# A change to a kernel

A Trainium2 kernel in raw Bass. Each change is traced through the code before it is run; then its result is given, and at the end why.

## The inputs

From the reference program:

~~~python
kernel_name = 'mk_vit_tower_d1_tok_img1024_r4_467c8d'
~~~

The reference program's inputs, by name, type and shape:

~~~text
x: float32 [64, 3, 224, 224]
L0_tok_W: float32 [256, 768]
L0_tok_b: float32 [256]
L0_attn_Wq: float32 [256, 256]
L0_attn_Wk: float32 [256, 256]
L0_attn_Wv: float32 [256, 256]
L0_attn_Wu: float32 [256, 256]
L0_attn_Wo: float32 [256, 256]
L0_ffn_input_patterns: float32 [2048, 256]
L0_ffn_process_input_weights: float32 [1024, 2048]
L0_ffn_process_values: float32 [1024, 128]
L0_ffn_output_input_weights: float32 [2048, 128]
L0_ffn_output_patterns: float32 [2048, 256]
~~~

## The kernel

This version passes the check below. Parts that the changes do not touch are left out, as marked.

~~~python
from contextlib import ExitStack
import numpy as np
import concourse.bass as bass
from concourse import mybir
F32 = mybir.dt.float32
F32R = mybir.dt.float32r
I32 = mybir.dt.int32
I16 = mybir.dt.int16
BF16 = mybir.dt.bfloat16
ALU = mybir.AluOpType
ACT = mybir.ActivationFunctionType
AX = mybir.AxisListType
P = 128
# ... lines 14 to 18 left out
KEY_ROUNDS = 8
PAIR = 2
def passes(a_hi, a_lo, b_hi, b_lo):
    return ((a_hi, b_hi), (a_hi, b_lo), (a_lo, b_hi))
def view(ap):
    return ap.bitcast(F32)
class Shapes:
    def __init__(self, x, tok_w, wq, patterns, process_w, process_v, output_w):
        self.images, self.chans, self.height, self.width = x.shape
        self.dim, patch_dim = tok_w.shape
        self.patch = 16
        assert patch_dim == self.chans * self.patch ** 2
        self.rows = self.height // self.patch
        self.cols = self.width // self.patch
# ... lines 33 to 35 left out
        self.head = 16
        self.halves = self.dim // P
        self.ksubs = 2 * self.chans
        self.n_in = patterns.shape[0]
        self.in_tiles = self.n_in // P
# ... lines 41 to 46 left out
class Weights:
    def __init__(self, nc, kept, ctx, s):
        def sb(name, shape, dt):
            return ctx.enter_context(nc.sbuf_tensor(name, shape, dt))
        self.ident = kept.enter_context(nc.sbuf_tensor("ident", [P, P], F32))
        self.acts = kept.enter_context(nc.sbuf_tensor("acts", [P, s.images * s.in_tiles], F32))
        self.head_mask = sb("head_mask", [P, P], F32)
        self.bias = sb("bias", [P, s.halves], F32)
        self.tok = [sb(f"tok_w_{x}", [P, s.ksubs, s.dim], F32R) for x in ("hi", "lo")]
        self.qkvu = [sb(f"qkvu_w_{x}", [P, s.halves, 4 * s.dim], F32R) for x in ("hi", "lo")]
        self.wo = [sb(f"wo_w_{x}", [P, s.halves, s.dim], F32R) for x in ("hi", "lo")]
        self.pat = [sb(f"pat_w_{x}", [P, s.halves, s.n_in], F32R) for x in ("hi", "lo")]
# ... lines 59 to 196 stand in the diff
        def sem(name):
            return ctx.enter_context(nc.semaphore(name))
        T, D, T2 = s.tile, s.dim, s.ptok
        HALF_W = s.cols // 2
        CHANS, QUARTER = s.chans, Pixels.QUARTER
        FFN_BANKS = 4
        FFN = s.in_tiles
# ... lines 204 to 219 stand in the diff
        gelu_sum = sb("gelu_sum", [P, 2, PAIR * FFN])
        stats = sb("stats", [T, 2 * PAIR, 6])
        moments = sb("moments", [T, 2, 2 * PAIR, 2])
        rstd = sb("rstd", [T, 2, 2 * PAIR])
# ... lines 224 to 227 left out
        head_sq = sb("head_sq", [T, PAIR, 2 * HEADS])
        newton = sb("newton", [T, PAIR, 2 * HEADS])
        NEWTON_STEPS = 11
        head_scale = sb("head_scale", [T, PAIR, 2 * HEADS])
# ... lines 232 to 237 stand in the diff
        x2_turned, ffn_done = sem("x2_turned"), sem("ffn_done")
        patch_high, h_t_made, h_copied, q_made = sem("patch_high"), sem("h_t_made"), sem("h_copied"), sem("q_made")
        k_made, tanh_made, squares_made = sem("k_made"), sem("tanh_made"), sem("squares_made")
        g_high, x2_high, gelu_done = sem("g_high"), sem("x2_high"), sem("gelu_done")
        pixels_turned, newton_step, scale_made = sem("pixels_turned"), sem("newton_step"), sem("scale_made")
        patch_low, h_low, stats_made, moments_made = sem("patch_low"), sem("h_low"), sem("stats_made"), sem("moments_made")
        v_made, gate_made, kv_masked, head_sq_made = sem("v_made"), sem("gate_made"), sem("kv_masked"), sem("head_sq_made")
        heads_gated, g_made, g_low, h2_made = sem("heads_gated"), sem("g_made"), sem("g_low"), sem("h2_made")
# ... lines 246 to 254 stand in the diff
            return slice(at, at + T)
        def flat(ap):
            return ap.rearrange("p t d -> p (t d)")
        block = ctx.enter_context(nc.Block())
# ... lines 259 to 266 stand in the diff
        def run_pair(steps, i, j, before=True, after=True, later=True):
            for what, n in ORDER:
                if what not in steps:
                    continue
                if what in ("f", "keep"):
                    if before:
                        steps[what](2 * i + j - 1, (j + 1) % 2, n)
                elif what in "ob":
                    if later:
                        steps[what](2 * i + j + 2, j, n)
                elif what in ("tok", "turn_h"):
                    if j == 0:
                        steps[what](i, 1)
                    elif after:
                        steps[what](i + 1, 0)
# ... lines 282 to 295 stand in the diff
                for j in range(2):
                    run_pair(steps, i, j)
            for j in range(2):
                run_pair(steps, s.quads - 1, j, after=j == 0, later=False)
# ... lines 300 to 302 left out
        def since(eng, semaphore, value):
            if not isinstance(value, int) or value > 0:
                eng.wait_ge(semaphore, value)
        def apart(eng, semaphore, value, other=None, other_value=0):
            if other is not None:
                since(eng, other, other_value)
            eng.wait_ge(semaphore, value)
            eng.sem_inc(waited[eng.engine], 1)
        @block.sync
        def _(sp):
# ... lines 313 to 319 stand in the diff
                for n in range(PAIR):
                    at = p * PAIR + n
                    img = h2_dram[at:at + 1] if isinstance(i, int) else h2_dram[bass.ds(at, 1)]
# ... lines 323 to 328 stand in the diff
                for j in range(2):
                    load(2 * i + j + 4, j)
                    store(i, j)
            for i in (s.quads - 2, s.quads - 1):
                for j in range(2):
                    store(i, j)
            for j in range(2):
# ... lines 336 to 344 stand in the diff
                    else:
# ... lines 346 to 353 stand in the diff
            def turn_h(i, j):
                p = 2 * i + j
                pe.wait_ge(h_t_made, 2 * p + 2)
                for img in range(PAIR):
                    since(pe, h2_made, 2 * p - 1 + img)
                    for t in range(2):
                        for m in range(s.halves):
                            last = pe.transpose(gb[2 + img][0:T, t * D + m * P:t * D + (m + 1) * P],
                                                h_t[:, m, tok_cols(img, t)], w.ident[:])
                    last.then_inc(h_turned, 1)
# ... lines 364 to 374 left out
                    last.then_inc(q_done, 1)
            def kvu_proj(i, j, n):
                p = 2 * i + j
# ... lines 378 to 383 stand in the diff
                at = (1 + mat) * D
                for t in range(2):
                    n = 0
# ... lines 387 to 392 left out
            def kv_prod(i, j, _):
# ... lines 394 to 396 left out
                for img in range(PAIR):
                    for m in range(s.halves):
                        at = (img * s.halves + m) * P
# ... lines 400 to 403 left out
            def heads(i, j, _):
# ... lines 405 to 414 left out
            def turn_tokens(p, made, turned, banks, free):
                pe.wait_ge(made, 2 * p + 2)
                for m in range(s.halves):
# ... lines 418 to 423 left out
                    last.then_inc(turned, 1)
            def turn_g(i, j, _):
# ... lines 426 to 428 left out
            def wo(i, j, _):
                p = 2 * i + j
                pe.wait_ge(g_low, 2 * p + 2)
                for img in range(PAIR):
                    for t in range(2):
                        n = 0
                        for d in range(s.halves):
                            for a, b in passes(*g_ts, *w.wo):
                                last = pe.matmul(gb[TURN_H[img]][0:T, t * D:(t + 1) * D], a[:, d, tok_cols(img, t)],
                                                 b[:, d, :], start=n == 0, stop=n == 3 * s.halves - 1)
                                n += 1
                    last.then_inc(wo_done, 1)
# ... lines 441 to 446 stand in the diff
                    for a, b in passes(*w.pat, *x2_ts):
                        last = pe.matmul(fb[f % FFN_BANKS][:, 0:T2], a[:, d, f * P:(f + 1) * P], b[:, d, :],
                                         start=n == 0, stop=n == 3 * s.halves - 1)
# ... lines 450 to 466 stand in the diff
                for m in range(s.halves):
                    act.wait_ge(tok_done, 2 * p + m + 1)
                    act.activation(h_ts[0][:, m], gb[TOK[m]][:, 0:T2], ACT.Identity, bias=w.bias[:, m:m + 1])
                    act.activation(h_t[:, m], gb[TOK[m]][:, 0:T2], ACT.Identity,
                                   bias=w.bias[:, m:m + 1]).then_inc(h_t_made, 1)
            def copy_h(i, j):
                p = 2 * i + j
                since(act, h2_made, 2 * p)
                for img in range(PAIR):
                    act.wait_ge(h_turned, 2 * p + img + 1)
                    act.activation(flat(h[:, img]), gb[2 + img][0:T, :], ACT.Copy).then_inc(h_copied, 1)
            def q_relu(i, j, _):
                p = 2 * i + j
                since(act, heads_done, 2 * p)
                for m in range(s.halves):
                    act.wait_ge(q_done, 2 * p + m + 1)
                    act.activation(q_t[:, m], gb[m][:, 0:T2], ACT.Relu, scale=s.head ** -0.5).then_inc(q_made, 1)
            def k_relu_or_tanh(i, j, n):
                p = 2 * i + j
                img, mat = divmod(n, 3)
                if mat == 0:
                    since(act, kv_done, p)
                    act.wait_ge(kvu_done, 6 * p + n + 1)
                    act.activation(flat(k[:, img]), gb[(2, 1)[img]][0:T, :], ACT.Relu,
                                   scale=s.head ** -0.5).then_inc(k_made, 1)
# ... lines 492 to 508 left out
            def high(p, turned, used, per, banks, dst, made):
                since(act, used, per * p)
                for m in range(s.halves):
                    act.wait_ge(turned, 2 * p + m + 1)
                    act.activation(dst[:, m], gb[banks[m]][:, 0:T2], ACT.Copy).then_inc(made, 1)
            def gelu(p, par, f):
# ... lines 515 to 517 left out
                for img in range(PAIR):
                    cols = fb[f % FFN_BANKS][:, img * s.tokens:(img + 1) * s.tokens]
                    at = img * FFN + f
# ... lines 521 to 526 stand in the diff
                "turn_x": lambda i, j, _: high(2 * i + j, x2_turned, ffn_done, FFN, X2, x2_ts[0], x2_high),
# ... lines 528 to 537 stand in the diff
                for h in range(2):
                    last = dve.transpose(pixels[:, 2 * c + h],
                                         raw[:, slot, h].rearrange("p i w j -> p w i j"))
# ... lines 541 to 547 stand in the diff
                for m in range(s.halves):
                    dve.wait_ge(h_t_made, 2 * p + m + 1)
                    dve.tensor_tensor(h_ts[1][:, m], h_t[:, m], view(h_ts[0][:, m]), ALU.subtract).then_inc(h_low, 1)
# ... lines 551 to 555 left out
            def h_moments(i, j):
                p = 2 * i + j
                since(dve, rstd_made, p)
                since(dve, moments_made, 2 * p)
                for img in range(PAIR):
                    dve.wait_ge(h_copied, 2 * p + img + 1)
                    for t in range(2):
                        last = dve.bn_stats(stats[:, 2 * img + t], h[:, img, t])
                last.then_inc(stats_made, 1)
                aggregate(p, 0)
            def v_or_gate(i, j, n):
                p = 2 * i + j
                img, mat = divmod(n, 3)
                if mat == 1:
# ... lines 570 to 572 left out
                    dve.tensor_tensor(v[:, img], gb[(3, 2)[img]][0:T, :].rearrange("p (t d) -> p t d", t=2),
                                      rstd_sq[:, 2 * img:2 * img + 2].unsqueeze(2).to_broadcast([T, 2, D]),
                                      ALU.mult).then_inc(v_made, 1)
                if mat == 2:
                    dve.wait_ge(tanh_made, 2 * p + img + 1)
                    dve.scalar_tensor_tensor(flat(gate[:, img]), flat(gate[:, img]), 1.0, gb[(0, 3)[img]][0:T, :],
                                             ALU.add, ALU.mult).then_inc(gate_made, 1)
# ... lines 580 to 585 stand in the diff
                                  gb[1][:].rearrange("p (n d) -> p n d", n=n),
                                  w.head_mask[:].unsqueeze(1).to_broadcast([P, n, P]), ALU.mult).then_inc(kv_masked, 1)
            def head_scales(p):
                steps = 0
                x, y, xy = (t[:].rearrange("t i h -> t (i h)") for t in (head_sq, head_scale, newton))
                def after(instruction):
# ... lines 592 to 594 left out
                    dve.wait_ge(newton_step, NEWTON_STEPS * p + steps)
# ... lines 596 to 603 left out
                dve.tensor_tensor(by_tile, by_tile, rstd_sq_half[:].unsqueeze(2).to_broadcast([T, 2 * PAIR, HEADS]),
                                  ALU.mult).then_inc(scale_made, 1)
                assert steps == NEWTON_STEPS
            def norm_and_gate(i, j, _):
                p = 2 * i + j
                for img in range(PAIR):
                    dve.wait_ge(squares_made, 2 * p + img + 1)
                    dve.tensor_tensor(flat(gate[:, img]), gb[(2, 0)[img]][0:T, :], flat(gate[:, img]),
                                      ALU.mult).then_inc(heads_gated, 1)
                    dve.reduce_sum(head_sq[:, img], work[:, img].rearrange("p t (h d) -> p (t h) d", d=s.head),
                                   axis=AX.X).then_inc(head_sq_made, 1)
# ... lines 615 to 617 left out
                for img in range(PAIR):
                    dve.tensor_tensor(work[:, img].rearrange("p t (h d) -> p (t h) d", d=s.head),
                                      gate[:, img].rearrange("p t (h d) -> p (t h) d", d=s.head),
                                      head_scale[:, img].unsqueeze(2).to_broadcast([T, 2 * HEADS, s.head]),
                                      ALU.mult).then_inc(g_made, 1)
            def low(p, high_made, banks, dst, made):
                for m in range(s.halves):
                    dve.wait_ge(high_made, 2 * p + m + 1)
                    dve.tensor_tensor(dst[1][:, m], gb[banks[m]][:, 0:T2], view(dst[0][:, m]),
                                      ALU.subtract).then_inc(made, 1)
            def residual(i, j, _):
# ... lines 629 to 631 left out
                for img in range(PAIR):
                    dve.wait_ge(wo_done, 2 * p + img + 1)
                    dve.tensor_tensor(flat(h2[:, j, img]), flat(h[:, img]), gb[TURN_H[img]][0:T, :],
                                      ALU.add).then_inc(h2_made, 1)
# ... lines 636 to 649 left out
            def keep_sums(p, par, _):
                dve.wait_ge(gelu_done, FFN * (p + 1))
                imgs = slice(p * PAIR, (p + 1) * PAIR) if isinstance(p, int) else bass.ds(p * PAIR, PAIR)
# ... lines 653 to 658 stand in the diff
                "turn_x": lambda i, j, _: low(2 * i + j, x2_high, X2, x2_ts, x2_low),
            })
# ... lines 661 to 666 stand in the diff
                pool.tensor_scalar(rstd[:, which], moments[:, which, :, 1], LN_EPS, None,
                                   ALU.add).then_inc(pool_step, 1)
                pool.wait_ge(pool_step, STEPS * p + n)
                return pool.tensor_tensor(rstd[:, which], rstd[:, which], minus_half[:], ALU.pow)
            def rstd_of_h(i, j):
                p = 2 * i + j
                apart(pool, moments_made, 2 * p + 1, squares_made, 2 * p)
                power(p, 0, 2).then_inc(pool_step, 1)
                apart(pool, pool_step, STEPS * p + 3)
                pool.tensor_scalar(rstd_half[:], rstd[:, 0], 0.5, None, ALU.mult)
                pool.tensor_tensor(rstd_sq[:], rstd[:, 0], rstd[:, 0], ALU.mult).then_inc(pool_step, 1)
                apart(pool, pool_step, STEPS * p + 4)
                pool.tensor_scalar(rstd_sq_half[:], rstd_sq[:], 0.5, None, ALU.mult).then_inc(rstd_made, 1)
            def rstd_of_h2(i, j, _):
                p = 2 * i + j
# ... lines 682 to 688 stand in the diff
        def sb(name, shape, dt=F32):
            return ctx.enter_context(nc.sbuf_tensor(name, shape, dt))
        def sem(name):
            return ctx.enter_context(nc.semaphore(name))
        B, D = s.images, s.dim
        IN_T, PROC_T, OUT_T = s.in_tiles, s.n_proc // P, s.n_out // P
        assert 2 * B == P and IN_T == OUT_T and s.k_in == s.k_out
        HALF = s.n_in // 2
        HALF_T = IN_T // 2
        ROUNDS = KEY_ROUNDS
# ... lines 699 to 725 left out
        assert sum(home.shape[1] for home in homes) == B
# ... lines 727 to 736 left out
        routed = [sb(f"routed_{n}", [P, D], F32R) for n in ("hi", "lo")]
        both_halves = sb("both_halves", [P, B], F32R)
        steps = sb("steps", [P, (ROUNDS + 1) * 6])
# ... lines 740 to 751 left out
        turn = [ctx.enter_context(nc.psum_tensor(f"rt{b}", [P, 512], F32)) for b in range(3)]
# ... lines 753 to 755 left out
        small_in, steps_in, masks_made, turned, copied = sem("small_in"), sem("steps_in"), sem("masks_made"), sem("turned"), sem("copied")
        acts_turned, wide_made, chosen = sem("acts_turned"), sem("wide_made"), sem("chosen")
        words_made, tried_made, signs_summed, counted, counted_too = sem("words_made"), sem("tried_made"), sem("signs_summed"), sem("counted"), sem("counted_too")
        summed, ahead_made, judged = sem("summed"), sem("ahead_made"), sem("judged")
# ... lines 760 to 772 left out
        block = ctx.enter_context(nc.Block())
        @block.sync
        def _(sp):
# ... lines 776 to 784 left out
            def rows(dram, at, n):
                first = at * s.tokens
# ... lines 787 to 806 left out
        def _(pool):
            pool.memset(other_half[:], 0.0).then_inc(masks_made, 1)
            pool.wait_ge(masks_made, 1)
            pool.affine_select(out=other_half[:], in_=other_half[:], compare_op=ALU.not_equal, fill=1.0, base=B,
                               pattern=[[-1, P]], channel_multiplier=1).then_inc(masks_made, 1)
            pool.wait_ge(masks_made, 2)
            pool.tensor_tensor(same_image[:], other_half[:], w.ident[:], ALU.add).then_inc(masks_made, 1)
            pool.wait_ge(masks_made, 3)
            pool.affine_select(out=same_image[:], in_=same_image[:], compare_op=ALU.not_equal, fill=1.0, base=-B,
                               pattern=[[-1, P]], channel_multiplier=1).then_inc(masks_made, 1)
            pool.memset(half_width[:], HALF / 2).then_inc(masks_made, 1)
            pool.memset(values[:, :, s.d_pv:], 1.0).then_inc(masks_made, 1)
# ... lines 819 to 978 left out
        def _(dve):
# ... lines 980 to 984 left out
            def look_through(search):
                dve.tensor_scalar(tried[:], steps[:, 0:5], float(LOWEST), None, ALU.add).then_inc(tried_made, 1)
                dve.wait_ge(tried_made, search * (ROUNDS + 1) + 1)
                def try_three(search, r):
                    n, at = search * ROUNDS + r, 6 * r
# ... lines 990 to 1017 left out
            def wide_top_k(stage):
# ... lines 1019 to 1022 left out
                words = key.bitcast(I16).rearrange("p (n w) -> p n w", w=2)
# ... lines 1024 to 1032 left out
                for n in range(2):
                    cols = slice(n * 512, (n + 1) * 512)
# ... lines 1035 to 1039 left out
            src = narrow[:]
            for r in range(s.k_proc // 8):
# ... lines 1042 to 1047 left out
                src = left[:]
# ... lines 1049 to 1051 left out
            dve.tensor_scalar(peak[:], peak[:], -1.0, None, ALU.mult).then_inc(softmax, 1)
# ... lines 1053 to 1061 left out
            dve.tensor_tensor(narrow[:], left[:], kept, ALU.mult).then_inc(chosen, 1)
# ... lines 1063 to 1066 left out
            dve.tensor_tensor(routed[1][:], prod[2][:, 0:D], view(routed[0][:]), ALU.subtract).then_inc(routed_low, 1)
            for f in range(B // 2):
                n, at = h2_home(2 * f)
                if at == 0:
                    dve.wait_ge(h2_in[n], 16 * (homes[n].shape[1] // GROUP))
# ... lines 1072 to 1074 left out
                dve.tensor_tensor(tiles, tiles, vectors.unsqueeze(2).to_broadcast([s.tile, 2, 2, D]),
                                  ALU.add).then_inc(added, 1)
def vit_tower_kernel(nc, x, tok_w, tok_b, wq, wk, wv, wu, wo, patterns, process_w, process_v,
                     output_w, output_p, pos, search_steps, out):
    s = Shapes(x, tok_w, wq, patterns, process_w, process_v, output_w)
    h2_dram = nc.dram_tensor("h2_dram", [s.images, s.tokens, s.dim], F32, kind="Internal").ap()
    with ExitStack() as kept:
# ... lines 1082 to 1089 stand in the diff
        "L0_ffn_input_patterns", "L0_ffn_process_input_weights", "L0_ffn_process_values",
        "L0_ffn_output_input_weights", "L0_ffn_output_patterns"]
def position_table(dim):
# ... lines 1093 to 1100 left out
def kernel(**inputs):
# ... lines 1102 to 1107 left out
    for name in _INS:
        a = _np.ascontiguousarray(inputs[name])
        arrays[f"in_{name}_dram"] = a
        args.append(nc.dram_tensor(f"in_{name}_dram", a.shape, _mybir.dt.from_np(a.dtype), kind="ExternalInput").ap())
    dim = inputs["L0_tok_W"].shape[0]
    arrays["position_dram"] = position_table(dim)
    args.append(nc.dram_tensor("position_dram", (dim,), F32, kind="ExternalInput").ap())
    arrays["search_steps_dram"] = search_steps()
    args.append(nc.dram_tensor("search_steps_dram", (P, (KEY_ROUNDS + 1) * 6), F32, kind="ExternalInput").ap())
    n, _, height, width = inputs["x"].shape
    shape = (n, (height // 16) * (width // 16), dim)
    args.append(nc.dram_tensor("out_dram", shape, F32, kind="ExternalOutput").ap())
# ... lines 1120 to 1122 left out
~~~

## The check

Each version is built for the chip and then run in the instruction-level simulator with its race detector on. The run must end, and the outputs must be finite and agree with the reference within bounds. A version can fail by a data race, a semaphore race, a deadlock, NaN or inf, wrong values, a read of memory that it has not written, or a refusal by the build. The simulator fills memory that was never written with NaN and refuses most reads of bytes that still belong to an earlier tile. The race detector takes semaphore waits and drains, with what follows from them, as order. Queue order serves between TensorE's matmuls and transposes, except in the row-tile case below; on another engine it does not order a compute instruction's write after an earlier compute instruction's read, whatever the distance. It also counts as data races, when nothing orders them, two engines on one PSUM bank and 32-partition quadrant, reads included; two matmuls from different row tiles of one tiling mode into one bank and quadrant; and two Pool instructions in which different Q7 cores both read or both write the same 16 partitions, the cores being counted from each operand's start partition. A wait on an engine's compute instruction covers its earlier compute instructions. Most reads of SBUF or PSUM bytes last written under another tensor's name are refused, padding included.

## Change 1, to the kernel above

~~~diff
--- before.py
+++ after.py
@@ -59,138 +59,29 @@
 class Pixels:
     SLOTS = 6
     QUARTER = 32
+    BEFORE = 2
     def __init__(self, nc, ctx, s, x):
-        self.s, self.x = s, x
+        self.s = s
+        self.x = x.rearrange("n c (r g i) w -> (n c r) g (i w)", g=4, i=4)
         self.raw = ctx.enter_context(nc.sbuf_tensor("raw", [P, self.SLOTS, 2, 2, s.cols, s.patch], F32))
         self.raw_in = [ctx.enter_context(nc.semaphore(f"raw_in{n}")) for n in range(self.SLOTS)]
         self.pad_in = ctx.enter_context(nc.semaphore("pad_in"))
-        assert PAIR * s.rows <= self.QUARTER and s.patch == 4 * P // self.QUARTER
+        assert PAIR * (s.rows + self.BEFORE) == self.QUARTER and s.patch == 4 * P // self.QUARTER
     def slot(self, j, c):
         return j * self.s.chans + c
-    def pad(self, eng):
-        s, used = self.s, PAIR * self.s.rows
-        spare = self.QUARTER - used
-        words = self.SLOTS * 4 * s.width
-        some = self.x[0].rearrange("c h w -> (c h w)")[0:spare * words].rearrange("(p y) -> p y", p=spare)
+    def load(self, eng, p, j, c, n):
+        s, slot, rows = self.s, self.slot(j, c), self.QUARTER // PAIR
+        first = ((p * PAIR + n) * s.chans + c) * s.rows - self.BEFORE
         for g in range(4):
-            at = g * self.QUARTER + used
-            eng.dma_start(self.raw[at:at + spare].rearrange("p s h i w j -> p (s h i w j)"), some).then_inc(self.pad_in, 16)
-    def load(self, sp, p, j, c):
-        s, slot = self.s, self.slot(j, c)
-        for n in range(PAIR):
-            at = p * PAIR + n
-            img = self.x[at:at + 1] if isinstance(p, int) else self.x[bass.ds(at, 1)]
-            rows = img[:, c].rearrange("n (r h g i) w -> g r (n h) (i w)", h=2, g=4, i=2)
-            for g in range(4):
-                first = g * self.QUARTER + n * s.rows
-                sp.dma_start(self.raw[first:first + s.rows, slot].rearrange("r h i w j -> r h (i w j)"),
-                             rows[g]).then_inc(self.raw_in[slot], 16)
-def prepare(nc, s, w, loaded_pixels, tok_w, tok_b, pos, mats, patterns):
-    with ExitStack() as ctx:
-        def sb(name, shape, dt=F32):
-            return ctx.enter_context(nc.sbuf_tensor(name, shape, dt))
-        def sem(name):
-            return ctx.enter_context(nc.semaphore(name))
-        tok_nat = sb("tok_nat", [P, s.halves, s.chans * s.patch ** 2])
-        mat_nat = sb("mat_nat", [P, 5, s.halves, s.dim])
-        pat_nat = sb("pat_nat", [P, s.in_tiles, s.dim])
-        bias_nat = sb("bias_nat", [P, 2, s.halves])
-        row_mean = sb("row_mean", [P, 4, s.halves])
-        banks = [ctx.enter_context(nc.psum_tensor(f"turn{b}", [P, 512], F32)) for b in range(4)]
-        tok_in, pat_in, bias_in = sem("tok_in"), sem("pat_in"), sem("bias_in")
-        mats_in = [sem(f"{n}_in") for n in "qkvuo"]
-        consts = sem("consts_made")
-        summed, averaged, centred = sem("rows_summed"), sem("rows_averaged"), sem("weights_centred")
-        turned = sem("weights_turned")
-        high = sem("weights_high")
-        low = sem("weights_low")
-        groups = []
-        for ks in range(s.ksubs):
-            c, half = divmod(ks, 2)
-            off = c + half * P * s.chans
-            groups.append(("tok", [tok_nat[:, e, off:off + s.chans * (P - 1) + 1:s.chans]
-                                   for e in range(s.halves)],
-                           [t[:, ks, :] for t in w.tok]))
-        for m in range(5):
-            for d in range(s.halves):
-                dst = w.wo if m == 4 else w.qkvu
-                at = 0 if m == 4 else m * s.dim
-                groups.append(("mat", [mat_nat[:, m, e, d * P:(d + 1) * P] for e in range(s.halves)],
-                               [t[:, d, at:at + s.dim] for t in dst]))
-        for d in range(s.halves):
-            for g in range(s.in_tiles // 4):
-                groups.append(("pat", [pat_nat[:, 4 * g + e, d * P:(d + 1) * P] for e in range(4)],
-                               [t[:, d, 4 * g * P:4 * (g + 1) * P] for t in w.pat]))
-        block = ctx.enter_context(nc.Block())
-        @block.sync
-        def _(sp):
-            sp.dma_start(tok_nat[:], tok_w.rearrange("(e p) k -> p e k", p=P)).then_inc(tok_in, 16)
-            for m in range(5):
-                sp.dma_start(mat_nat[:, m], mats[m].rearrange("(e p) d -> p e d", p=P)).then_inc(mats_in[m], 16)
-            for j in range(2):
-                for c in range(s.chans):
-                    loaded_pixels.load(sp, j, j, c)
-            sp.dma_start(pat_nat[:], patterns.rearrange("(t p) d -> p t d", p=P)).then_inc(pat_in, 16)
-        @block.scalar
-        def _(act):
-            with nc.allow_non_contiguous_dma("256 words of bias and position"):
-                act.dma_start(bias_nat[:, 0], tok_b.rearrange("(h p) -> p h", p=P)).then_inc(bias_in, 16)
-                act.dma_start(bias_nat[:, 1], pos.rearrange("(h p) -> p h", p=P)).then_inc(bias_in, 16)
-            loaded_pixels.pad(act)
-            for n, (_, src, (hi, _)) in enumerate(groups):
-                act.wait_ge(turned, n + 1)
-                act.activation(hi, banks[n % 4][:, 0:P * len(src)], ACT.Copy).then_inc(high, 1)
-        @block.gpsimd
-        def _(pool):
-            pool.memset(w.ident[:], 0.0).then_inc(consts, 1)
-            pool.memset(w.head_mask[:], 1.0).then_inc(consts, 1)
-            pool.wait_ge(consts, 2)
-            pool.affine_select(out=w.ident[:], in_=w.ident[:], compare_op=ALU.not_equal, fill=1.0, base=0,
-                               pattern=[[-1, P]], channel_multiplier=1).then_inc(consts, 1)
-            by_head = w.head_mask[:].rearrange("p (h d) -> p h d", d=s.head)
-            pool.affine_select(out=by_head, in_=by_head, compare_op=ALU.is_ge, fill=0.0, base=0,
-                               pattern=[[-s.head, P // s.head], [0, s.head]],
-                               channel_multiplier=1).then_inc(consts, 1)
-            pool.wait_ge(consts, 4)
-            pool.affine_select(out=by_head, in_=by_head, compare_op=ALU.is_ge, fill=0.0, base=s.head - 1,
-                               pattern=[[s.head, P // s.head], [0, s.head]],
-                               channel_multiplier=-1).then_inc(consts, 1)
-        @block.vector
-        def _(dve):
-            for m in range(4):
-                dve.wait_ge(mats_in[m], 16)
-                dve.reduce_sum(row_mean[:, m], mat_nat[:, m], axis=AX.X).then_inc(summed, 1)
-                dve.wait_ge(summed, m + 1)
-                dve.tensor_scalar(row_mean[:, m], row_mean[:, m], 1.0 / s.dim, None, ALU.mult).then_inc(averaged, 1)
-                dve.wait_ge(averaged, m + 1)
-                for e in range(s.halves):
-                    last = dve.tensor_scalar(mat_nat[:, m, e], mat_nat[:, m, e], row_mean[:, m, e:e + 1], None,
-                                             ALU.subtract)
-                last.then_inc(centred, 1)
-            dve.wait_ge(bias_in, 32)
-            dve.tensor_tensor(w.bias[:], bias_nat[:, 0], bias_nat[:, 1], ALU.add)
-            for n, (_, src, (hi, lo)) in enumerate(groups):
-                dve.wait_ge(high, n + 1)
-                dve.tensor_tensor(lo, banks[n % 4][:, 0:P * len(src)], view(hi), ALU.subtract).then_inc(low, 1)
-        @block.tensor
-        def _(pe):
-            pe.wait_ge(consts, 5)
-            for n, (kind, src, _) in enumerate(groups):
-                m = (n - s.ksubs) // s.halves
-                if kind == "tok":
-                    pe.wait_ge(tok_in, 16)
-                elif kind == "pat":
-                    pe.wait_ge(pat_in, 16)
-                elif m < 4:
-                    pe.wait_ge(centred, m + 1)
-                else:
-                    pe.wait_ge(mats_in[m], 16)
-                if n >= 4:
-                    pe.wait_ge(low, n - 3)
-                for e, piece in enumerate(src):
-                    last = pe.transpose(banks[n % 4][:, e * P:(e + 1) * P], piece, w.ident[:])
-                last.then_inc(turned, 1)
-def tower(nc, s, w, loaded_pixels, h2_dram):
+            at = g * self.QUARTER + n * rows
+            into = self.raw[at:at + rows, slot].rearrange("r h i w j -> r (h i w j)")
+            if isinstance(first, int) and first < 0:
+                eng.dma_start(into[0:-first], self.x[0:-first, g]).then_inc(self.pad_in, 16)
+                eng.dma_start(into[-first:], self.x[0:first + rows, g]).then_inc(self.raw_in[slot], 16)
+            else:
+                where = slice(first, first + rows) if isinstance(first, int) else bass.ds(first, rows)
+                eng.dma_start(into, self.x[where, g]).then_inc(self.raw_in[slot], 16)
+def tower(nc, s, w, loaded_pixels, tok_w, tok_b, pos, mats, patterns, h2_dram):
     with ExitStack() as ctx:
         def sb(name, shape, dt=F32):
             return ctx.enter_context(nc.sbuf_tensor(name, shape, dt))
@@ -204,16 +95,21 @@
         HEADS = D // s.head
         raw, raw_in, pad_in = loaded_pixels.raw, loaded_pixels.raw_in, loaded_pixels.pad_in
         pixels = sb("pixels", [P, s.ksubs, s.cols, QUARTER])
-        patch = [sb(f"patch_{n}", [P, 2, s.ksubs, T2], F32R) for n in ("hi", "lo")]
+        patch = [sb(f"patch_{n}", [P, s.ksubs, T2], F32R) for n in ("hi", "lo")]
         h_t = sb("h_t", [P, s.halves, T2])
         h_ts = [sb(f"h_t_{n}", [P, s.halves, T2], F32R) for n in ("hi", "lo")]
         h = sb("h", [T, PAIR, 2, D])
         h2 = sb("h2", [T, 2, PAIR, 2, D])
         q_t = sb("q_t", [P, s.halves, T2])
-        k = sb("k", [T, PAIR, 2, D])
-        v = sb("v", [T, PAIR, 2, D])
-        gate = sb("gate", [T, PAIR, 2, D])
-        work = sb("work", [T, PAIR, 2, D])
+        shared = sb("shared", [P, 4 * PAIR * 2 * D])
+        k, v, gate, work = (shared[0:T, n * PAIR * 2 * D:(n + 1) * PAIR * 2 * D].rearrange(
+            "p (i t d) -> p i t d", i=PAIR, t=2) for n in range(4))
+        TOK_WORDS = s.halves * s.chans * s.patch ** 2
+        tok_nat = shared[:, 0:TOK_WORDS].rearrange("p (e h k) -> p e h k", e=s.halves, h=2)
+        mat_nat = shared[:, TOK_WORDS:TOK_WORDS + 5 * s.halves * D].rearrange("p (m e d) -> p m e d", m=5, e=s.halves)
+        pat_nat = sb("pat_nat", [P, s.in_tiles, D])
+        bias_nat = sb("bias_nat", [P, 2, s.halves])
+        row_mean = sb("row_mean", [P, 4, s.halves])
         kv = sb("kv", [P, PAIR, s.halves, P])
         g_ts = [sb(f"g_t_{n}", [P, s.halves, T2], F32R) for n in ("hi", "lo")]
         x2_ts = [sb(f"x2_t_{n}", [P, s.halves, T2], F32R) for n in ("hi", "lo")]
@@ -232,6 +128,29 @@
         gb = [ctx.enter_context(nc.psum_tensor(f"gen{b}", [P, 512], F32)) for b in range(4)]
         fb = [ctx.enter_context(nc.psum_tensor(f"ffn{b}", [P, 512], F32)) for b in range(FFN_BANKS)]
         h2_stored = [sem(f"h2_stored{n}") for n in range(2)]
+        tok_in, pat_in, bias_in, bias_made = sem("tok_in"), sem("pat_in"), sem("bias_in"), sem("bias_made")
+        mats_in = [sem(f"{n}_in") for n in "qkvuo"]
+        consts = sem("consts_made")
+        summed, averaged, centred = sem("rows_summed"), sem("rows_averaged"), sem("weights_centred")
+        wt_turned, wt_high, wt_low = sem("wt_turned"), sem("wt_high"), sem("wt_low")
+        groups = []
+        for ks in range(s.ksubs):
+            c, half = divmod(ks, 2)
+            groups.append(("tok", [tok_nat[:, e, half, c::s.chans] for e in range(s.halves)],
+                           [t[:, ks, :] for t in w.tok]))
+        for m in range(5):
+            for d in range(s.halves):
+                dst = w.wo if m == 4 else w.qkvu
+                at = 0 if m == 4 else m * D
+                groups.append(("mat", [mat_nat[:, m, e, d * P:(d + 1) * P] for e in range(s.halves)],
+                               [t[:, d, at:at + D] for t in dst]))
+        for d in range(s.halves):
+            for g in range(s.in_tiles // 4):
+                groups.append(("pat", [pat_nat[:, 4 * g + e, d * P:(d + 1) * P] for e in range(4)],
+                               [t[:, d, 4 * g * P:4 * (g + 1) * P] for t in w.pat]))
+        TOK_GROUPS = range(s.ksubs)
+        MAT_GROUPS = range(s.ksubs, s.ksubs + 5 * s.halves)
+        PAT_GROUPS = range(MAT_GROUPS.stop, len(groups))
         tok_done, h_turned = sem("tok_done"), sem("h_turned")
         q_done, kvu_done, kv_done = sem("q_done"), sem("kvu_done"), sem("kv_done")
         heads_done, g_turned, wo_done = sem("heads_done"), sem("g_turned"), sem("wo_done")
@@ -246,9 +165,9 @@
         x2_made, x2_low, sums_kept = sem("x2_made"), sem("x2_low"), sem("sums_kept")
         pool_step, rstd_made, rstd2_made = sem("pool_step"), sem("rstd_made"), sem("rstd2_made")
         def turned_pixels(ks):
-            return pixels[:, ks, :, 0:PAIR * s.rows].rearrange("p w (n r) -> p n w r", n=PAIR)
-        def patch_part(part, j, ks):
-            return part[:, j, ks].rearrange("p (n w r) -> p n w r", n=PAIR, w=s.cols)
+            return pixels[:, ks].rearrange("p w (n r) -> p n w r", n=PAIR)[:, :, :, Pixels.BEFORE:]
+        def patch_part(part, ks):
+            return part[:, ks].rearrange("p (n w r) -> p n w r", n=PAIR, w=s.cols)
         TOK, TURN_H, X2 = (1, 3), (2, 3), (0, 1)
         def tok_cols(img, t):
             at = img * s.tokens + t * T
@@ -259,8 +178,8 @@
         waited = {e.engine: sem(f"waited_{n}") for n, e in (("pe", nc.tensor), ("dve", nc.vector), ("pool", nc.gpsimd))}
         ORDER = [(step.rstrip("0123456789"), int("0" + step.lstrip("abcdefghijklmnopqrstuvwxyz_")))
                  for step in (
-            "kvu0 kvu1 q f0 kvu2 o0 kvu3 f1 kvu4 b0 kvu5 f2 kv b1 f3 f4 heads tok f5 o1 f6 f7 turn_g b2 "
-            "f8 b3 wo f9 o2 f10 b4 norm turn_h f11 f12 b5 f13 f14 turn_x f15 keep").split()]
+            "kvu0 kvu1 q f0 kvu2 o0 kvu3 f1 kvu4 o1 kvu5 f2 kv o2 f3 f4 heads tok f5 b0 f6 b1 f7 b2 turn_g "
+            "f8 b3 f9 wo b4 f10 norm turn_h f11 b5 f12 f13 f14 turn_x f15 keep").split()]
         for kind, count in (("f", FFN), ("o", CHANS), ("b", s.ksubs)):
             assert [n for what, n in ORDER if what == kind] == list(range(count))
         LAST = s.pairs - 1
@@ -271,6 +190,8 @@
                 if what in ("f", "keep"):
                     if before:
                         steps[what](2 * i + j - 1, (j + 1) % 2, n)
+                    elif what == "f" and n % 2 == 0 and "pat" in steps:
+                        steps["pat"](PAT_GROUPS[n // 2])
                 elif what in "ob":
                     if later:
                         steps[what](2 * i + j + 2, j, n)
@@ -282,14 +203,11 @@
                 else:
                     steps[what](i, j, n)
         def run_all(eng, steps):
-            for j in range(2):
-                for what, n in ORDER:
-                    if what in "ob" and what in steps:
-                        steps[what](j, j, n)
-                if j == 0:
-                    for what in ("tok", "turn_h"):
-                        if what in steps:
-                            steps[what](0, 0)
+            if "start" in steps:
+                steps["start"]()
+            for what, n in ORDER:
+                if what in "ob" and what in steps:
+                    steps[what](1, 1, n)
             run_pair(steps, 0, 0, before=False)
             run_pair(steps, 0, 1)
             with eng.Fori(1, s.quads - 1) as i:
@@ -313,7 +231,8 @@
             def load(p, j):
                 for c in range(CHANS):
                     sp.wait_ge(pixels_turned, CHANS * (p - 2) + c + 1)
-                    loaded_pixels.load(sp, p, j, c)
+                    for n in range(PAIR):
+                        loaded_pixels.load(sp, p, j, c, n)
             def store(i, j):
                 p = 2 * i + j
                 sp.wait_ge(h2_made, 2 * p + 2)
@@ -323,6 +242,16 @@
                     for t in range(2):
                         sp.dma_start(img.rearrange("n (r g w) d -> g w r (n d)", g=2, w=HALF_W)[t],
                                      h2[:, j, n, t]).then_inc(h2_stored[j], 16)
+            for e in range(s.halves):
+                for h in range(2):
+                    rows = tok_w[e * P:(e + 1) * P].rearrange("e (g h x) -> h e g x", h=2, g=4)
+                    sp.dma_start(tok_nat[:, e, h].rearrange("p (g x) -> p g x", g=4), rows[h]).then_inc(tok_in, 16)
+            for c in range(CHANS):
+                loaded_pixels.load(sp, 0, 0, c, 0)
+            sp.dma_start(pat_nat[:], patterns.rearrange("(t p) d -> p t d", p=P)).then_inc(pat_in, 16)
+            for c in range(CHANS):
+                for n in range(PAIR):
+                    loaded_pixels.load(sp, 1, 1, c, n)
             for j in range(2):
                 load(2 + j, j)
             with sp.Fori(0, s.quads - 2) as i:
@@ -336,9 +265,35 @@
                 sp.wait_ge(h2_stored[j], 16 * 2 * PAIR * s.quads)
         @block.tensor
         def _(pe):
+            def turn_weights(n):
+                kind, src, _ = groups[n]
+                m = (n - s.ksubs) // s.halves
+                if kind == "tok":
+                    pe.wait_ge(tok_in, 16 * 2 * s.halves)
+                elif kind == "pat":
+                    pe.wait_ge(pat_in, 16)
+                elif m < 4:
+                    pe.wait_ge(centred, m + 1)
+                else:
+                    pe.wait_ge(mats_in[m], 16)
+                if n >= FFN_BANKS:
+                    pe.wait_ge(wt_low, n + 1 - FFN_BANKS)
+                for e, piece in enumerate(src):
+                    last = pe.transpose(fb[n % FFN_BANKS][:, e * P:(e + 1) * P], piece, w.ident[:])
+                last.then_inc(wt_turned, 1)
+            def start():
+                pe.wait_ge(consts, 5)
+                for n in TOK_GROUPS:
+                    turn_weights(n)
+                tok(0, 0)
+                for n in MAT_GROUPS:
+                    turn_weights(n)
+                turn_h(0, 0)
             def tok(i, j):
                 p = 2 * i + j
-                pe.wait_ge(patch_low, s.ksubs * (p + 1))
+                first = isinstance(p, int) and p == 0
+                if not first:
+                    pe.wait_ge(patch_low, s.ksubs * (p + 1))
                 for m in range(s.halves):
                     if m == 0:
                         since(pe, kv_masked, p)
@@ -346,8 +301,11 @@
                         since(pe, gate_made, 2 * p)
                     n = 0
                     for ks in range(s.ksubs):
+                        if first and m == 0:
+                            pe.wait_ge(wt_low, ks + 1)
+                            pe.wait_ge(patch_low, ks + 1)
                         for a, b in passes(*w.tok, *patch):
-                            last = pe.matmul(gb[TOK[m]][:, 0:T2], a[:, ks, m * P:(m + 1) * P], b[:, j, ks],
+                            last = pe.matmul(gb[TOK[m]][:, 0:T2], a[:, ks, m * P:(m + 1) * P], b[:, ks],
                                              start=n == 0, stop=n == 3 * s.ksubs - 1)
                             n += 1
                     last.then_inc(tok_done, 1)
@@ -378,6 +336,8 @@
                 img, mat = divmod(n, 3)
                 if n == 0:
                     pe.wait_ge(h_low, 2 * p + 2)
+                    if isinstance(p, int) and p == 0:
+                        pe.wait_ge(wt_low, MAT_GROUPS.stop)
                 bank, reader, value = ((2, h_copied, 2 * p + 1), (3, h_copied, 2 * p + 2), (0, q_made, 2 * p + 1),
                                        (1, q_made, 2 * p + 2), (2, k_made, 2 * p + 1), (3, v_made, 2 * p + 1))[n]
                 pe.wait_ge(reader, value)
@@ -441,6 +401,8 @@
             def ffn(p, par, f):
                 if f == 0:
                     pe.wait_ge(x2_low, 2 * p + 2)
+                    if isinstance(p, int) and p == 0:
+                        pe.wait_ge(wt_low, PAT_GROUPS.stop)
                 since(pe, gelu_done, FFN * p + f + 1 - FFN_BANKS)
                 n = 0
                 for d in range(s.halves):
@@ -450,17 +412,40 @@
                         n += 1
                 last.then_inc(ffn_done, 1)
             run_all(pe, {
+                "start": start, "pat": turn_weights,
                 "tok": tok, "turn_h": turn_h, "q": q_proj, "kvu": kvu_proj, "kv": kv_prod,
                 "heads": heads, "wo": wo, "f": ffn, "turn_g": turn_g,
                 "turn_x": lambda i, j, _: turn_tokens(2 * i + j, x2_made, x2_turned, X2, None),
             })
         @block.scalar
         def _(act):
+            def weights_high(n):
+                _, src, (hi, _) = groups[n]
+                act.wait_ge(wt_turned, n + 1)
+                act.activation(hi, fb[n % FFN_BANKS][:, 0:P * len(src)], ACT.Copy).then_inc(wt_high, 1)
+            def start():
+                for c in range(CHANS):
+                    loaded_pixels.load(act, 0, 0, c, 1)
+                for m in range(5):
+                    act.dma_start(mat_nat[:, m], mats[m].rearrange("(e p) d -> p e d", p=P)).then_inc(mats_in[m], 16)
+                with nc.allow_non_contiguous_dma("256 words of bias and position"):
+                    act.dma_start(bias_nat[:, 0], tok_b.rearrange("(h p) -> p h", p=P)).then_inc(bias_in, 16)
+                    act.dma_start(bias_nat[:, 1], pos.rearrange("(h p) -> p h", p=P)).then_inc(bias_in, 16)
+                for c in range(CHANS):
+                    for ks in (2 * c, 2 * c + 1):
+                        weights_high(ks)
+                    for ks in (2 * c, 2 * c + 1):
+                        split_pixels(0, 0, ks)
+                act.wait_ge(bias_made, 1)
+                tok(0, 0)
+                for n in MAT_GROUPS:
+                    weights_high(n)
+                copy_h(0, 0)
             def split_pixels(p, j, ks):
                 act.wait_ge(pixels_turned, CHANS * p + ks // 2 + 1)
                 if ks == 0:
-                    since(act, tok_done, 2 * p - 2)
-                act.activation(patch_part(patch[0], j, ks), turned_pixels(ks), ACT.Copy).then_inc(patch_high, 1)
+                    since(act, tok_done, 2 * p)
+                act.activation(patch_part(patch[0], ks), turned_pixels(ks), ACT.Copy).then_inc(patch_high, 1)
             def tok(i, j):
                 p = 2 * i + j
                 since(act, kvu_done, 6 * p)
@@ -521,6 +506,7 @@
                     last = act.activation(cols, cols, ACT.Gelu, accum_out=gelu_sum[:, par, at:at + 1])
                 last.then_inc(gelu_done, 1)
             run_all(act, {
+                "start": start, "pat": weights_high,
                 "b": split_pixels, "tok": tok, "turn_h": copy_h, "q": q_relu, "kvu": k_relu_or_tanh,
                 "heads": squares, "f": gelu,
                 "turn_g": lambda i, j, _: high(2 * i + j, g_turned, wo_done, 2, TOK, g_ts[0], g_high),
@@ -528,10 +514,39 @@
             })
         @block.vector
         def _(dve):
+            def weights_low(n):
+                _, src, (hi, lo) = groups[n]
+                dve.wait_ge(wt_high, n + 1)
+                dve.tensor_tensor(lo, fb[n % FFN_BANKS][:, 0:P * len(src)], view(hi), ALU.subtract).then_inc(wt_low, 1)
+            def centre(m):
+                dve.wait_ge(mats_in[m], 16)
+                dve.reduce_sum(row_mean[:, m], mat_nat[:, m], axis=AX.X).then_inc(summed, 1)
+                dve.wait_ge(summed, m + 1)
+                dve.tensor_scalar(row_mean[:, m], row_mean[:, m], 1.0 / D, None, ALU.mult).then_inc(averaged, 1)
+                dve.wait_ge(averaged, m + 1)
+                for e in range(s.halves):
+                    last = dve.tensor_scalar(mat_nat[:, m, e], mat_nat[:, m, e], row_mean[:, m, e:e + 1], None,
+                                             ALU.subtract)
+                last.then_inc(centred, 1)
+            def start():
+                for c in range(CHANS):
+                    turn_pixels(0, 0, c)
+                    for ks in (2 * c, 2 * c + 1):
+                        weights_low(ks)
+                    for ks in (2 * c, 2 * c + 1):
+                        split_pixels(0, 0, ks)
+                dve.wait_ge(bias_in, 32)
+                dve.tensor_tensor(w.bias[:], bias_nat[:, 0], bias_nat[:, 1], ALU.add).then_inc(bias_made, 1)
+                for m in range(4):
+                    centre(m)
+                tok(0, 0)
+                for n in MAT_GROUPS:
+                    weights_low(n)
+                h_moments(0, 0)
             def turn_pixels(p, j, c):
                 slot = loaded_pixels.slot(j, c)
                 if isinstance(p, int) and p == 0 and c == 0:
-                    dve.wait_ge(pad_in, 64)
+                    dve.wait_ge(pad_in, 16 * 4)
                 since(dve, patch_high, s.ksubs * (p - 1) + 2 * c + 2)
                 since(dve, patch_low, s.ksubs * (p - 1) + 2 * c + 2)
                 dve.wait_ge(raw_in[slot], 16 * 4 * PAIR * (p // 2 + 1) if isinstance(p, int) else 16 * 4 * PAIR // 2 * (p - j + 2))
@@ -541,7 +556,7 @@
                 last.then_inc(pixels_turned, 1)
             def split_pixels(p, j, ks):
                 dve.wait_ge(patch_high, s.ksubs * p + ks + 1)
-                dve.tensor_tensor(patch_part(patch[1], j, ks), turned_pixels(ks), view(patch_part(patch[0], j, ks)),
+                dve.tensor_tensor(patch_part(patch[1], ks), turned_pixels(ks), view(patch_part(patch[0], ks)),
                                   ALU.subtract).then_inc(patch_low, 1)
             def tok(i, j):
                 p = 2 * i + j
@@ -580,6 +595,8 @@
             def mask_kv(i, j, _):
                 p = 2 * i + j
                 since(dve, heads_done, 2 * p)
+                if isinstance(p, int) and p == 0:
+                    dve.wait_ge(consts, 5)
                 dve.wait_ge(kv_done, p + 1)
                 n = PAIR * s.halves
                 dve.tensor_tensor(kv[:].rearrange("p i m d -> p (i m) d"),
@@ -653,6 +670,7 @@
                 dve.tensor_copy(w.acts[:].rearrange("p (t u b) -> p t u b", u=2, b=s.images)[:, :, :, imgs],
                                 gelu_sum[:, par].rearrange("p (b u t) -> p t u b", u=2, b=PAIR)).then_inc(sums_kept, 1)
             run_all(dve, {
+                "start": start, "pat": weights_low,
                 "o": turn_pixels, "b": split_pixels, "tok": tok, "turn_h": h_moments, "kvu": v_or_gate, "kv": mask_kv,
                 "heads": norm_and_gate, "wo": residual, "norm": normalise, "keep": keep_sums,
                 "turn_g": lambda i, j, _: low(2 * i + j, g_high, TOK, g_ts, g_low),
@@ -661,6 +679,19 @@
         @block.gpsimd
         def _(pool):
             STEPS = 4
+            pool.memset(w.ident[:], 0.0).then_inc(consts, 1)
+            pool.memset(w.head_mask[:], 1.0).then_inc(consts, 1)
+            pool.wait_ge(consts, 2)
+            pool.affine_select(out=w.ident[:], in_=w.ident[:], compare_op=ALU.not_equal, fill=1.0, base=0,
+                               pattern=[[-1, P]], channel_multiplier=1).then_inc(consts, 1)
+            by_head = w.head_mask[:].rearrange("p (h d) -> p h d", d=s.head)
+            pool.affine_select(out=by_head, in_=by_head, compare_op=ALU.is_ge, fill=0.0, base=0,
+                               pattern=[[-s.head, P // s.head], [0, s.head]],
+                               channel_multiplier=1).then_inc(consts, 1)
+            pool.wait_ge(consts, 4)
+            pool.affine_select(out=by_head, in_=by_head, compare_op=ALU.is_ge, fill=0.0, base=s.head - 1,
+                               pattern=[[s.head, P // s.head], [0, s.head]],
+                               channel_multiplier=-1).then_inc(consts, 1)
             pool.memset(minus_half[:], -0.5).then_inc(pool_step, 1)
             pool.wait_ge(pool_step, 1)
             def power(p, which, n):
@@ -682,7 +713,7 @@
                 apart(pool, moments_made, 2 * p + 2, x2_made, 2 * p)
                 power(p, 1, 5).then_inc(rstd2_made, 1)
             run_all(pool, {
-                "turn_h": rstd_of_h, "wo": rstd_of_h2,
+                "start": lambda: rstd_of_h(0, 0), "turn_h": rstd_of_h, "wo": rstd_of_h2,
             })
 def route(nc, s, w, process_w, process_v, output_w, output_p, search_steps, h2_dram, out):
     with ExitStack() as ctx:
@@ -1082,8 +1113,7 @@
         with ExitStack() as ctx:
             w = Weights(nc, kept, ctx, s)
             loaded_pixels = Pixels(nc, ctx, s, x)
-            prepare(nc, s, w, loaded_pixels, tok_w, tok_b, pos, (wq, wk, wv, wu, wo), patterns)
-            tower(nc, s, w, loaded_pixels, h2_dram)
+            tower(nc, s, w, loaded_pixels, tok_w, tok_b, pos, (wq, wk, wv, wu, wo), patterns, h2_dram)
         route(nc, s, w, process_w, process_v, output_w, output_p, search_steps, h2_dram.rearrange("n t d -> (n t) d"),
               out.rearrange("n t d -> (n t) d"))
 _INS = ["x", "L0_tok_W", "L0_tok_b", "L0_attn_Wq", "L0_attn_Wk", "L0_attn_Wv", "L0_attn_Wu", "L0_attn_Wo",
~~~

### Trace

1. The diff, hunk by hunk.
 - `Pixels`: x is viewed as (n c r) g (i w). Each load moves 16 patch rows per image and quarter. `pad_in` now counts only the negative-start part.
 - `prepare` is removed and its work moves into `tower`.
 - Buffers: `patch` loses its j dimension. `k, v, gate, work` become views of `shared`, which also holds `tok_nat` and `mat_nat`. `pat_nat`, `bias_nat` and `row_mean` are new.
 - Semaphores `wt_turned/wt_high/wt_low`, `bias_made` and others are added, with `groups` and its three ranges.
 - `turned_pixels` and `patch_part` change, and `ORDER` is rearranged.
 - `run_pair` gains a "pat" branch; `run_all` gains "start".
 - SP: loads and weight DMAs move in.
 - PE, ACT and DVE: `start`, "pat" and weight helpers over banks `fb`.
 - Pool: masks move in, and "start" runs `rstd_of_h(0, 0)`.
 - The call to `prepare` goes.

2. Sizes. `PAIR * (s.rows + BEFORE) == 32` gives rows = 14. With the square images taken, cols = 14, tokens = 196 and T2 = 392. `halves` = 2 (dim 256), chans = 3, ksubs = 6, and FFN = 16 because ORDER holds f0 to f15. Each is consistent with the asserts on ORDER.

3. Pixel loads. For p=0, n=0, c=0, first = -2: `into[0:2]` takes `x[0:2]` on `pad_in`, and `into[2:16]` takes `x[0:14]` on `raw_in`. Four quarters give `pad_in` 64, which equals `16 * 4`. For n=1, first = 42 - 2 = 40. The last load ends at the final row of x, so nothing runs out of bounds. Each slot receives 8 DMAs, 128, which is the wait for p=0. SP issues n=0 and ACT issues n=1, and the wait is for the full sum, so no partial count is relied on.

4. Does the weight order still match the pixels? The row in a patch is now 4g + 2h + i. `tok_w` is cut as `(g h x)` with x = 96 = 2 rows × 16 × 3 channels, so h picks the same 2-row group. `tok_nat[:, e, half, c::s.chans]` gives 128 columns in order g, i, j. `turned_pixels` skips the first two rows of each 16, leaving 14. They agree.

5. Space. `shared` is 4 × 1024 words = 16384 B, like the four tensors it replaces. `TOK_WORDS` = 1536 plus 2560 for `mat_nat` is 4096 words, an exact fit. `patch` falls by 18816 B, `pat_nat` adds 16384 B, and the small ones add 48 B. The tower's total shrinks.

6. Can k or v overwrite raw weights still being read? The first k write waits `kvu_done`, whose matmul follows every tok and mat transpose on PE, and PE waited for `centred` or `mats_in`. A wait on an engine's compute instruction covers its earlier compute instructions, and centring is ordered through `centred`. That closes the aliasing for k and v. Some gate and work lines are left out.

7. Single `patch`. ACT waits `tok_done >= 2p` before ks 0. For p=1 that is 2, reached in `start`. In pair 0, `tok` calls tok(0,1) before b0, so the p=2 split waits 4, which has an issuer ahead of it. DVE writes the low part only after `patch_high`, so it inherits that order.

8. Start phase, groups 0 to 15. TOK is 0..5 and MAT is 6..15. PE n=4 waits `wt_low >= 1`. DVE does turn_pixels(c=0), weights_low(0) and weights_low(1), so 1 arrives. ACT splits, then DVE splits; `tok(0,0)` on PE waits `wt_low` and `patch_low` up to 6 each. DVE raises `bias_made`, then centres m=0..3, then runs tok. ACT waits `bias_made` before its tok. PE then turns n=6 with wait 3 and so on. DVE raises `wt_low` to 16 in its MAT loop. No cycle here. Bank reuse of `fb[n % 4]` is covered by `wt_low`, since DVE's read follows `wt_high`.

9. Pattern groups, 16 to 23. The new branch is `elif what == "f" and n % 2 == 0 and "pat" in steps`, inside `if what in ("f", "keep")`. Before it stands the unchanged `if what not in steps: continue`. Which engines reach the branch?
 - PE: the dict has `"f": ffn`, so f0, f2, ..., f14 call turn_weights(16..23).
 - ACT: the dict has `"f": gelu`, so weights_high(16..23) is called.
 - DVE: the keys are start, pat, o, b, tok, turn_h, kvu, kv, heads, wo, norm, keep, turn_g and turn_x. There is no "f".

10. Does the "keep" key carry DVE into the branch? It enters the outer `if`, but the elif demands `what == "f"`. The dict's lines are complete: the hunk prints from `run_all(dve, {` to turn_g, and the kernel prints turn_x and `})` right after. So `weights_low` is never called for n >= 16, and nothing else increments `wt_low`.

11. Following the counts. `wt_low` stops at 16. PE n=16 waits 13, n=17 waits 14, n=18 waits 15 and n=19 waits 16; all pass. At f8 of pair 0, n=20 waits `wt_low >= 17`, which never comes. PE stops there, before b-independent work such as `wo`. ACT then stops in weights_high(20) at `wt_turned >= 21`, and DVE stops in `residual` at `wo_done`. Even past that point, `ffn` at p=0 would wait for `wt_low >= 24`.

12. Is anything met earlier? Groups 16 to 19 write banks 0 to 3 after DVE's reads of groups 12 to 15 are waited for; ACT's copies wait `wt_turned`. In Pool's masks the waits for 2 and 4 `consts` are kept, and DVE's mask_kv waits 5. No earlier race shows in the printed lines.

13. Forecast: the run should stop on every schedule, with PE stuck on `wt_low >= 17` in the first pair, because the DVE dictionary lacks the key that gates "pat". The low parts of the pattern weights would also stay unwritten, but their reader lies beyond the hang.

Verdict before the run: it deadlocks (chance of passing: 3 in 100).

### Result

The version deadlocked.

~~~text
DeadlockException: Deadlock detected!
simulate(): machine quiescent with 45 timeline(s) still parked — deadlock:
  core 0 I-2893: parked on SemWait { wait: SyncWait { sync_type: semaphore, id: 122, ant_name: Some("wt_turned"), wait_mode: sem_ge_imm, wait_value: Some(21), wait_reg: None }, receive_overhead_ns: 8 }
  core 0 I-3844: parked on SemWait { wait: SyncWait { sync_type: semaphore, id: 135, ant_name: Some("patch_high"), wait_mode: sem_ge_imm, wait_value: Some(16), wait_reg: None }, receive_overhead_ns: 7 }
  core 0 I-4630: parked on SemWait { wait: SyncWait { sync_type: semaphore, id: 151, ant_name: Some("moments_made"), wait_mode: sem_ge_imm, wait_value: Some(2), wait_reg: None }, receive_overhead_ns: 8 }
  core 0 I-6430: parked on SemWait { wait: SyncWait { sync_type: semaphore, id: 159, ant_name: Some("h2_made"), wait_mode: sem_ge_reg, wait_value: None, wait_reg: Some("SP_tmp_335") }, receive_overhead_ns: 0 }
  core 0 I-897: parked on SemWait { wait: SyncWait { sync_type: semaphore, id: 124, ant_name: Some("wt_low"), wait_mode: sem_ge_imm, wait_value: Some(17), wait_reg: None }, receive_overhead_ns: 29 }
[cut]
~~~

## Trying a fix

Steps 9 to 11 found it: PE I-897 wants `wt_low` 17 and ACT I-2893 `wt_turned` 21. DVE parks earlier than traced, on `patch_high` 16, at b3. The list is cut. Repair: dispatch "pat" ahead of the `what not in steps` skip.

~~~diff
--- before.py
+++ after.py
@@ -186,4 +186,6 @@
         def run_pair(steps, i, j, before=True, after=True, later=True):
             for what, n in ORDER:
+                if what == "f" and n % 2 == 0 and not before and "pat" in steps:
+                    steps["pat"](PAT_GROUPS[n // 2])
                 if what not in steps:
                     continue
@@ -191,6 +193,4 @@
                     if before:
                         steps[what](2 * i + j - 1, (j + 1) % 2, n)
-                    elif what == "f" and n % 2 == 0 and "pat" in steps:
-                        steps["pat"](PAT_GROUPS[n // 2])
                 elif what in "ob":
                     if later:
~~~

PE, ACT and DVE now each take groups 16 to 23 at f0 to f14 of the first pair, so `wt_low` reaches 24 before `ffn(0, ...)` needs it. All three follow ORDER, and DVE's new waits on `wt_high` look to work already ahead on ACT, so no cycle shows. Space is unchanged. The remaining risk is a race in `shared` or the reordered steps beyond the old stop, partly in left-out lines; a pass is likely. Chance of passing: 86 in 100.

The patched version passed the check.

The run confirms that the first pair and everything after it complete, so `shared` and the reordered steps raise no failure in this check; the patched version was not run on a chip. The patch cures the fault: VectorE now issues groups 16 to 23. It gives up no part of the change and keeps the pattern groups among the first pair's steps. By the printed lines, a do-nothing "f" entry in VectorE's dictionary would also serve (not run).

## Why change 1 failed

A `wait_ge` for a value that its semaphore has not yet reached passes only if some instruction raises the semaphore to the awaited value. The rule comes from the code: the part of VectorE in the pattern groups hung on a key that its dictionary lacks. Before the change, `prepare` looped over all groups on VectorE, outside any step dictionary. A chip would hang too: the Trainium skill's page on debugging hangs lists unsatisfiable semaphore waits as a cause (not run).

The trace in hindsight. The forecast was right, by the right cause; steps 9 to 11 decided it. Step 11 is false in "DVE stops in `residual` at `wo_done`": ORDER has "f8 b3 f9 wo", so VectorE stops earlier, at b3. The first result settles that the start phase, with groups 0 to 15, gets through, and the pass of the patched version bears out that no second fault lay behind the hang. Step 2 took square images, and step 6 left some gate and work lines open; neither bears on the hang.

To carry over. When a shared schedule walker calls an added step under another step's name, check each engine's dictionary for that name ahead of any early `continue`, and count whether every engine in the semaphore chain issues its part.
